# A change to a kernel

A Trainium2 kernel in raw Bass. Each change is traced through the code before it is run; then its result is given, and at the end why.

## The inputs

The reference program's inputs, by name, type and shape:

~~~text
L0_attn_x: float32 [4, 1024, 128]
L0_attn_wq: float32 [128, 128]
L0_attn_w_down: float32 [128, 64]
L0_attn_wk_up: float32 [64, 128]
L0_attn_wv_up: float32 [64, 128]
L0_attn_wo: float32 [128, 128]
L0_ffn_gate_w: float32 [8, 128]
L0_ffn_w1: float32 [8, 128, 128]
L0_ffn_b1: float32 [8, 128]
L0_ffn_w2: float32 [8, 128, 128]
L0_ffn_b2: float32 [8, 128]
L0_ffn_w3: float32 [8, 128, 128]
L0_ffn_b3: float32 [8, 128]
L0_ffn_sw1: float32 [256, 128]
L0_ffn_sw2: float32 [256, 128]
L0_ffn_sw3: float32 [128, 256]
L1_attn_fc1_w: float32 [128, 128]
L1_attn_fc1_b: float32 [128]
L1_attn_in_proj_w: float32 [512, 128]
L1_attn_conv_w: float32 [256, 4]
L1_attn_conv_b: float32 [256]
L1_attn_x_proj_w: float32 [40, 256]
L1_attn_dt_proj_w: float32 [256, 8]
L1_attn_dt_proj_b: float32 [256]
L1_attn_A_log: float32 [256, 16]
L1_attn_D: float32 [256]
L1_attn_out_proj_w: float32 [128, 256]
L1_attn_fc2_w: float32 [128, 128]
L1_attn_fc2_b: float32 [128]
L1_ffn_gate_w: float32 [8, 128]
L1_ffn_lb_bias: float32 [8]
L1_ffn_expert_gate_w: float32 [8, 64, 128]
L1_ffn_expert_up_w: float32 [8, 64, 128]
L1_ffn_expert_down_w: float32 [8, 128, 64]
L1_ffn_shared_gate_w: float32 [128, 128]
L1_ffn_shared_up_w: float32 [128, 128]
L1_ffn_shared_down_w: float32 [128, 128]
~~~

## The kernel

This version passes the check below. Parts that the changes do not touch are left out, as marked.

~~~python
from contextlib import ExitStack
import numpy as np
import concourse.bass as bass
from concourse import mybir
F32 = mybir.dt.float32
BF16 = mybir.dt.bfloat16
ALU = mybir.AluOpType
ACT = mybir.ActivationFunctionType
AX = mybir.AxisListType
P = 128
E = 128
B, T = 4, 1024
N = B * T
NT = N // P
CH = 512
NCH = N // CH
TPC = CH // P
CPB = T // CH
BANK = 512
H, D = 16, 8
GH = 4
# ... lines 22 to 28 left out
MASKED = -1e30
# ... lines 30 to 34 left out
    def __init__(self, eng, sem, base=0):
        self.eng, self.sem, self.base, self.n = eng, sem, base, 0
# ... lines 37 to 48 left out
    def tensor(self, name, shape, source, dt=F32):
        t = self.ctx.enter_context(self.nc.sbuf_tensor(f"{self.tag}_{name}", shape, dt))
        self.to(t[:, :, :] if len(shape) == 3 else t[:, :], source)
        return t
# ... lines 53 to 59 left out
def norm_transpose(nc, g, visit, loads=(), load_x=False, route=None):
    with ExitStack() as ctx:
        sb = lambda name, shape, dt=F32: ctx.enter_context(nc.sbuf_tensor(f"norm{visit}_{name}", shape, dt))
        sem = lambda name: ctx.enter_context(nc.semaphore(f"norm{visit}_{name}"))
        X, xnT, PS, ident, stats = g.X, g.xnT, g.PS, g.ident, g.stats
# ... lines 65 to 68 left out
        half, stat_steps, rstd_ready, normed, transposed, stored = g.half, g.stat_steps, g.rstd_ready, g.normed, g.transposed, g.stored
# ... lines 70 to 75 left out
        x_loaded = [sem(f"x_loaded{b}") for b in range(B)] if load_x else []
        block = ctx.enter_context(nc.Block())
        @block.sync
        def _(sp):
            if load_x:
                x_tiles = g.x_dram.rearrange("b (n p) e -> p (b n) e", p=P)
                for b in range(B):
                    sp.dma_start(X[:, b * NT // B:(b + 1) * NT // B, :], x_tiles[:, b * NT // B:(b + 1) * NT // B, :]).then_inc(x_loaded[b], 16)
                for dst, name in ((g.ident, "ident"), (g.identb, "identb")):
                    sp.dma_start(dst[:, :], g.w[name]).then_inc(g.consts_loaded, 16)
            for group in loads:
                for dst, src in group.pairs:
                    sp.dma_start(dst, src).then_inc(group.loaded, 16)
        @block.gpsimd
        def _(pool):
            if load_x:
                pool.memset(half[:, :], -0.5).then_inc(half_set, 1)
                pool.wait_ge(half_set, 1)
            pool.wait_ge(stat_steps, steps_before + STAT_STEPS)
            for c in range(NCH):
                tiles = slice(c * TPC, (c + 1) * TPC)
                pool.tensor_tensor(rstd[:, tiles], tmp[:, 3, tiles], half[:, tiles], ALU.pow).then_inc(rstd_ready, 1)
# ... lines 98 to 157 left out
        def _(act):
            act.preload_act_table(ACT.Copy)
            with act.Fori(0, NCH // TURNS) as i:
                for k in range(TURNS):
                    c = TURNS * i + k
                    act.wait_ge(transposed, credits_before + TURNS + c + 1)
                    act.activation(xnT[:, bass.ds(c * CH, CH)], PS[:, k, :], ACT.Copy).then_inc(stored, 1)
            act.wait_ge(stored, credits_before + TURNS + NCH)
def make_globals(nc, ctx, w, out):
    sb = lambda name, shape, dt=F32: ctx.enter_context(nc.sbuf_tensor(name, shape, dt))
# ... lines 168 to 171 left out
    g.xnT = sb("xnT", [P, N])
    g.ident, g.identb = sb("ident_sb", [P, P]), sb("identb_sb", [P, P], BF16)
    g.half = sb("half", [P, NT])
    g.PS = ctx.enter_context(nc.psum_tensor("PS", [P, 8, BANK], F32))
    g.stat_steps, g.rstd_ready, g.normed, g.transposed, g.stored = (
        ctx.enter_context(nc.semaphore(name)) for name in ("norm_steps", "rstd_ready", "normed", "transposed", "stored"))
    g.consts_loaded = ctx.enter_context(nc.semaphore("consts_loaded"))
# ... lines 179 to 184 stand in the diff
NJ = T // P
VW = 32
def qkv_loads(nc, ctx, g):
# ... lines 188 to 191 left out
    q.cos, q.sin = (q.tensor(n, [P, T], g.w[n]) for n in ("cos", "sin"))
    return q
def project_qkv(nc, g, q):
    with ExitStack() as ctx:
        sb = lambda name, shape, dt=F32: ctx.enter_context(nc.sbuf_tensor(f"qkv_{name}", shape, dt))
        sem = lambda name: ctx.enter_context(nc.semaphore(f"qkv_{name}"))
        xnT, PS = g.xnT, g.PS
        w_down, wq, wq_swap, wk, wk_swap, wv, cos, sin = q.w_down, q.wq, q.wq_swap, q.wk, q.wk_swap, q.wv, q.cos, q.sin
# ... lines 200 to 203 left out
        lat_done, lat_stored, qk_done, swap_done, v_done, v_stored = map(sem, (
            "lat_done", "lat_stored", "qk_done", "swap_done", "v_done", "v_stored"))
        cos_taken, swap_taken, rotated, rest_ready = map(sem, ("cos_taken", "swap_taken", "rotated", "rest_ready"))
        part_ready = [sem(f"part_ready{part}") for part in range(3)]
        written = [sem(f"written{k}") for k in range(2)]
        block = ctx.enter_context(nc.Block())
        WRITES = 2 * 3 * 16
        @block.sync
        def _(sp):
            for k in range(2):
                sp.sem_inc(written[k], WRITES)
            with sp.Fori(0, B) as b:
                for k in range(CPB):
                    for part in range(3):
                        sp.wait_ge(part_ready[part], part // 2 + CPB * b + k + 1)
                        for which in range(2):
                            sp.dma_start(g.qk_parts[which, part, bass.ds(b * H // GH, H // GH), :, :, k * CH:(k + 1) * CH].rearrange("g d h t -> (g d h) t"),
                                         parts[:, k, part, which, :]).then_inc(written[k], 16)
            for k in range(2):
                sp.wait_ge(written[k], WRITES + B * WRITES)
# ... lines 224 to 244 left out
        def _(dve):
# ... lines 246 to 248 left out
            def rotate(c, k, before):
# ... lines 250 to 252 left out
                dve.tensor_tensor(by_cos[:, :, :], PS[:, 2 * k:2 * k + 2, :], table(cos), ALU.mult).then_inc(cos_taken, 1)
                dve.wait_ge(swap_done, c + 1)
                dve.tensor_tensor(by_sin[:, :, :], PS[:, 4:6, :], table(sin), ALU.mult).then_inc(swap_taken, 1)
# ... lines 256 to 258 left out
                dve.tensor_tensor(rot[:, k, :, :], by_cos[:, :, :], by_sin[:, :, :], ALU.add).then_inc(rotated, 1)
# ... lines 260 to 271 left out
        def _(pool):
            pool.sem_inc(part_ready[2], 1)
            with pool.Fori(0, B) as b:
                for k in range(CPB):
                    c = CPB * b + k
                    pool.wait_ge(part_ready[0], c + 1)
                    pool.wait_ge(part_ready[2], c + 1)
                    pool.tensor_tensor(rest[:, :, :], rot[:, k, :, :], parts[:, k, 0, :, :], ALU.subtract).then_inc(rest_ready, 1)
        @block.scalar
        def _(act):
            act.preload_act_table(ACT.Copy)
            def latent(c, k, reused):
# ... lines 284 to 286 left out
                act.activation(latT[:, k, :], PS[0:LAT, 6, :], ACT.Copy).then_inc(lat_stored, 1)
# ... lines 288 to 307 left out
def runs(which):
    found = []
    for term, pair in enumerate(SPLITS):
        if term > 0 and SPLITS[term - 1][which] == pair[which]:
            part, first, n = found.pop()
# ... lines 313 to 318 left out
EARLY = (B - 1) * H
RING = 3
NU = 5 * GH
# ... lines 322 to 332 left out
NM = len(MAXIMA)
# ... lines 334 to 339 left out
def attend(nc, g):
    with ExitStack() as ctx:
        sb = lambda name, shape, dt=F32: ctx.enter_context(nc.sbuf_tensor(f"att_{name}", shape, dt))
        sem = lambda name: ctx.enter_context(nc.semaphore(f"att_{name}"))
        PS = g.PS
# ... lines 345 to 355 left out
        sums = sb("sums", [2 * EARLY, CH])
# ... lines 357 to 365 left out
        block = ctx.enter_context(nc.Block())
# ... lines 367 to 372 left out
        def body(group):
            def run(eng):
                group(eng, 0, True, False, False)
                with eng.Fori(1, NG - 2) as i:
                    group(eng, i, False, False, False)
                group(eng, NG - 2, False, True, False)
                group(eng, NG - 1, False, True, True)
            return run
# ... lines 381 to 491 left out
        def _(act):
# ... lines 493 to 506 left out
            def group(act, i, first, late, last):
                for n in range(NU):
# ... lines 509 to 520 left out
                    act.activation(prob[:, n % NP_SLOTS, 0:width], scores_bank(n)[:, 0:width], ACT.Exp,
                                   scale=float(D) ** -0.5).then_inc(exp_done, 1)
# ... lines 523 to 525 left out
        def _(pe):
# ... lines 527 to 581 left out
            def group(pe, i, first, late, last):
                count = 0 if last else TURN if late else GH * NM
                base = LEAD + GH * NM * i
                for n in range(NU):
# ... lines 586 to 588 left out
                    banks = [k for k in range(n * GH * NM // NU, (n + 1) * GH * NM // NU) if k < count]
# ... lines 590 to 620 left out
def attention_out(nc, g, e):
    with ExitStack() as ctx:
        sb = lambda name, shape, dt=F32: ctx.enter_context(nc.sbuf_tensor(f"ao_{name}", shape, dt))
        sem = lambda name: ctx.enter_context(nc.semaphore(f"ao_{name}"))
        X, PS = g.X, g.PS
# ... lines 626 to 634 left out
        block = ctx.enter_context(nc.Block())
        @block.sync
        def _(sp):
            sp.sem_inc(divided, 2)
            sp.dma_start(wo[:, :], g.w["wo"]).then_inc(w_in, 16)
            def load(b):
                for k in range(CPB):
                    sp.wait_ge(divided, CPB * b + k + 1)
                    heads, tokens = bass.ds(b * H, H), slice(k * CH, (k + 1) * CH)
                    sp.dma_start(num[:, k, :], g.heads[heads, 0:D, tokens]).then_inc(heads_in[k], 16)
                    sp.dma_start(inv[:, k, :], g.inverses[heads, :, tokens].to_broadcast([H, D, CH])).then_inc(heads_in[k], 16)
            load(0)
            sp.dma_start(inverse[:, :], g.heads[EARLY:, D, :].rearrange("i (k t) -> i k t", k=CPB)).then_inc(sums_in, 16)
            with sp.Fori(1, B - 1) as b:
                load(b)
            sp.wait_ge(inverse_out, 16)
            load(B - 1)
            for dst, src in e.pairs:
                sp.dma_start(dst, src).then_inc(e.loaded, 16)
        @block.scalar
        def _(act):
            act.dma_start(b3[:, :], g.w["b3_rows"]).then_inc(b3_in, 16)
            act.dma_start(part_of_row[:, :], g.w["part_of_row"]).then_inc(b3_in, 16)
            for dst, src in e.route.pairs:
                act.dma_start(dst, src).then_inc(e.route.loaded, 16)
            act.preload_act_table(ACT.Copy)
            act.wait_ge(b3_in, 32)
            act.activation(b3_part[:, 0, :], b3[:, :], ACT.Copy).then_inc(b3_rounded, 1)
            act.wait_ge(b3_steps, 1)
            act.activation(b3_part[:, 1, :], b3_rest[:, :], ACT.Copy).then_inc(b3_rounded, 1)
            act.wait_ge(inverted, 1)
            act.dma_start(g.inverses[EARLY:, :, :].rearrange("i a (k t) -> i (a k) t", k=CPB), inverse[:, :]).then_inc(inverse_out, 16)
            act.wait_ge(b3_steps, 2)
            for part in range(3):
                act.activation(b3_part[:, part, :], b3_part[:, part, :], ACT.Identity, scale=part_of_row[:, part:part + 1]).then_inc(b3_picked, 1)
        @block.gpsimd
        def _(pool):
            steps = Steps(pool, b3_steps)
            pool.wait_ge(b3_rounded, 1)
            steps.mark(pool.tensor_tensor(b3_rest[:, :], b3[:, :], b3_part[:, 0, :], ALU.subtract))
            pool.wait_ge(b3_rounded, 2)
            steps.mark(pool.tensor_tensor(b3_part[:, 2, :], b3_rest[:, :], b3_part[:, 1, :], ALU.subtract))
            pool.wait_ge(b3_picked, 3)
            steps.done(pool.tensor_tensor(b3_part[:, 0, :], b3_part[:, 0, :], b3_part[:, 1, :], ALU.add))
            steps.done(pool.tensor_tensor(e.b3_rows[:, :, :].rearrange("r e h -> r (e h)"), b3_part[:, 0, :], b3_part[:, 2, :], ALU.add))
        @block.vector
        def _(dve):
# ... lines 682 to 686 left out
            def add(c, k):
                dve.wait_ge(mixed, 2 + c + 1)
                x = X[:, bass.ds(c * TPC, TPC), :]
                dve.tensor_tensor(x, x, PS[:, k, :].rearrange("p (j e) -> p j e", e=E), ALU.add).then_inc(added, 1)
# ... lines 691 to 709 left out
        def _(pe):
            pe.wait_ge(w_in, 16)
            pe.sem_inc(added, 2)
            with pe.Fori(0, B) as b:
                for k in range(CPB):
                    c = CPB * b + k
                    pe.wait_ge(divided, 2 + c + 1)
                    pe.wait_ge(added, c + 1)
                    for j in range(TPC):
                        last = pe.matmul(PS[:, k, j * P:(j + 1) * P], headT[:, k, j * P:(j + 1) * P], wo[:, :], start=True, stop=True)
                    last.then_inc(mixed, 1)
# ... lines 721 to 728 left out
    e.sel = e.tensor("sel", [GROWS, NE, P], g.w["sel_gate"], BF16)
# ... lines 730 to 732 left out
def route_first(nc, g, w):
    with ExitStack() as ctx:
        sb = lambda name, shape, dt=F32: ctx.enter_context(nc.sbuf_tensor(f"r0_{name}", shape, dt))
        sem = lambda name: ctx.enter_context(nc.semaphore(f"r0_{name}"))
        xnT, PS = g.xnT, g.PS
# ... lines 738 to 742 left out
        block = ctx.enter_context(nc.Block())
        SOFTMAX = 2
        @block.tensor
        def _(pe):
            pe.wait_ge(dve_steps, ROUTE_STEPS)
            for n in range(NT):
                last = pe.transpose(turned_bank(PS, n, GROWS), by_token[:, n, :], g.identb[:, :])
                if n % 8 == 7:
                    last.then_inc(turned, 1)
        @block.scalar
        def _(act):
            act.preload_act_table(ACT.Exp)
            act.wait_ge(dve_steps, SOFTMAX)
            act.activation(s[:, :, :], tmp[:, :, :], ACT.Exp).then_inc(exp_done, 1)
            for q in range(NT // 8):
                act.wait_ge(turned, q + 1)
                act.activation(w.gT[0:GROWS, q * 8 * P:(q + 1) * 8 * P], PS[0:GROWS, 1 + q, :].bitcast(BF16), ACT.Copy).then_inc(stored, 1)
            act.wait_ge(stored, NT // 8)
# ... lines 761 to 785 left out
def first_ffn(nc, g, w):
    with ExitStack() as ctx:
        sb = lambda name, shape, dt=F32: ctx.enter_context(nc.sbuf_tensor(f"f0_{name}", shape, dt))
        sem = lambda name: ctx.enter_context(nc.semaphore(f"f0_{name}"))
        X, xnT, PS, gT, b3_rows = g.X, g.xnT, g.PS, w.gT, w.b3_rows
        w1, w2, w3, b1, b2, sw1, sw2, sw3, sel = w.w1, w.w2, w.w3, w.b1, w.b2, w.sw1, w.sw2, w.sw3, w.sel
# ... lines 792 to 797 left out
        x2_done, prod_ready, summed, hid_ready, out_done, added, stats_ready = map(sem, (
            "x2_done", "prod_ready", "summed", "hid_ready", "out_done", "added", "stats_ready"))
        block = ctx.enter_context(nc.Block())
        GATE, UP, X3, X2, OUT = 0, 2, 4, 6, 7
        NS = NE + NSH
# ... lines 803 to 819 left out
        def _(pool):
            pool.sem_inc(summed, 1)
            def chunk(c, k):
                for e in range(1, NE):
                    pool.wait_ge(summed, (NE - 1) * c + e)
                    pool.wait_ge(prod_ready, 2 + NE * c + e + 1)
                    pool.tensor_tensor(yT[:, k, :], yT[:, k, :], prod[:, e % 2, :], ALU.add).then_inc(summed, 1)
            chunks(pool, chunk)
# ... lines 828 to 846 left out
        def _(dve):
# ... lines 848 to 852 left out
            def finish(c):
                dve.wait_ge(out_done, 2 + c + 1)
                x = X[:, bass.ds(c * TPC, TPC), :]
                dve.tensor_tensor(x, x, PS[:, OUT, :].rearrange("p (j e) -> p j e", e=E), ALU.add).then_inc(added, 1)
# ... lines 857 to 861 left out
            def chunk(c, k, before):
                def gated(e):
                    dve.wait_ge(gate_done, NE * c + e + 1)
                    dve.wait_ge(x3_done, 1 + NS * c + e)
                    dve.tensor_tensor(xm[:, e % 2, :], xnT[:, bass.ds(c * CH, CH)], PS[:, GATE + e % 2, :], ALU.mult).then_inc(xm_ready, 1)
                def product(e):
# ... lines 868 to 870 left out
                    else:
                        dve.wait_ge(summed, 1 + (NE - 1) * c + max(e - 2, 0))
                    dve.wait_ge(x2_done, 1 + NE * c + e + 1)
                    dve.scalar_tensor_tensor(yT[:, k, :] if e == 0 else prod[:, e % 2, :], PS[:, X2, :], b2[:, e:e + 1], x3s[:, e % 2, :],
                                             ALU.add, ALU.mult).then_inc(prod_ready, 1)
                def shared(t):
# ... lines 877 to 880 left out
                    dve.tensor_tensor(hid[:, k, t, :], h[:, s % 2, :], PS[:, X3 + s % 2, :], ALU.mult).then_inc(hid_ready, 1)
# ... lines 882 to 899 left out
        def _(pe):
# ... lines 901 to 905 left out
            def finish(c, k):
                pe.wait_ge(added, 1 + c)
                pe.wait_ge(hid_ready, 1 + NSH * (c + 1))
                pe.wait_ge(summed, 1 + (NE - 1) * (c + 1))
                for j in range(TPC):
                    tokens, out = slice(j * P, (j + 1) * P), PS[:, OUT, j * P:(j + 1) * P]
# ... lines 912 to 915 left out
            def chunk(c, k, before):
                x = xnT[:, bass.ds(c * CH, CH)]
                gates = gT[0:GROWS, bass.ds(c * CH, CH)]
                def gate(e):
                    pe.wait_ge(xm_ready, NE * c + e + 1)
                    pe.matmul(PS[:, GATE + e % 2, :], sel[:, e, :], gates, start=True, stop=True).then_inc(gate_done, 1)
# ... lines 922 to 952 left out
def attention(nc, g, q):
    with nc.sbuf_tensor("V", [P, B * 4, T // P, 32], F32) as g.V:
        project_qkv(nc, g, q)
# ... lines 956 to 961 stand in the diff
    sb = lambda name, shape, dt=F32: ctx.enter_context(nc.sbuf_tensor(f"m_{name}", shape, dt))
    m = Loads(nc, ctx, "m_w")
    m.fc1, m.in_proj = m.tensor("fc1", [P, P], g.w["fc1"]), m.tensor("in_proj", [P, 2 * DI, P], g.w["in_proj"])
    m.fc1_b = m.tensor("fc1_b", [P, 1], g.w["fc1_b"])
    m.conv_w, m.conv_b = m.tensor("conv_w", [P, DI, KC], g.w["conv_w"]), m.tensor("conv_b", [P, DI], g.w["conv_b"])
    m.x_proj = m.tensor("x_proj", [P, DI, 2 * NS + R], g.w["x_proj"])
    m.dt_proj = sb("dt_proj", [2 * NS + R, DI, P])
    m.to(m.dt_proj[2 * NS:, :, :], g.w["dt_proj"])
# ... lines 970 to 976 stand in the diff
    m.bc = sb("bc", [6 * NS, N], BF16)
    m.a = sb("a", [P, DI, NS])
    return m
def mamba_in(nc, g, m):
    with ExitStack() as ctx:
        sb = lambda name, shape, dt=F32: ctx.enter_context(nc.sbuf_tensor(f"mi_{name}", shape, dt))
        sem = lambda name: ctx.enter_context(nc.semaphore(f"mi_{name}"))
        PS, xnT = g.PS, g.xnT
        fc1, in_proj, x_proj, dt_proj = m.fc1, m.in_proj, m.x_proj, m.dt_proj
        fc1_b, conv_w, conv_b, dt_b, a_log, fc2_b = m.fc1_b, m.conv_w, m.conv_b, m.dt_b, m.a_log, m.fc2_b
        w_in_x, b_in_x = sb("w_in_x", [P, 2 * DI, P]), sb("b_in_x", [P, 2 * DI])
# ... lines 988 to 999 stand in the diff
        block = ctx.enter_context(nc.Block())
        CONV = KC * DI
        X_BANK, Z_BANK, LOW_BANK, DT_BANK = 0, 4, 0, 2
        def ahead(eng, early, late):
            early(0, 0, 0)
            def sequence(b, last):
                for k in range(CPB):
                    c = CPB * b + k
                    if k == 0:
                        early(b, 1, c + 1)
                    elif not last:
                        early(b + 1, 0, c + 1)
                    late(b, k, c)
            with eng.Fori(0, B - 1) as b:
                sequence(b, False)
# ... lines 1015 to 1020 stand in the diff
            pool.wait_ge(m.loaded, m.all)
            pool.tensor_tensor(g.X[:, :, :], g.X[:, :, :], fc2_b[:, :].rearrange("p (a e) -> p a e", a=1).to_broadcast([P, NT, E]),
                               ALU.add).then_inc(pool_seen, 1)
            with pool.Fori(0, B) as b:
                for k in range(CPB):
                    c = CPB * b + k
                    pool.wait_ge(part2_ready, c + 1)
                    pool.wait_ge(rest_ready, 2 + c + 1)
                    pool.sem_inc(pool_seen, 1)
                    pool.tensor_copy(part1[:, k, :], rest[:, k, :]).then_inc(part1_ready, 1)
                    pool.wait_ge(top_ready, 2 + c + 1)
                    pool.wait_ge(soft_steps, 3 * (c + 1))
                    pool.sem_inc(pool_seen, 1)
                    pool.tensor_tensor(m.dt[:, :, tokens(c)], top[:, k, :, :], soft[:, k, :, :], ALU.add).then_inc(dt_ready, 1)
        @block.scalar
        def _(act):
# ... lines 1037 to 1041 left out
            act.activation(w_in_x[:, :, :].rearrange("p a b -> p (a b)"), PS[:, 6, :], ACT.Copy).then_inc(fused_stored, 1)
            act.activation(b_in_x[:, :], PS[:, 7, 0:2 * DI], ACT.Copy).then_inc(fused_stored, 1)
            act.wait_ge(fused_stored, 2)
            def take_x(b, k, c):
                act.wait_ge(x_done, c + 1)
                act.wait_ge(conv_steps, CONV * (c + 1))
                both = lambda turn: PS[:, X_BANK + 2 * turn:X_BANK + 2 * turn + DI, :]
# ... lines 1049 to 1055 left out
            def silus(b, k, c):
                act.wait_ge(z_done, c + 1)
                for half in range(DI):
                    last = act.activation(m.sz[:, half, tokens(c)], PS[:, Z_BANK + 2 * k + half, :], ACT.Silu, bias=b_in_x[:, DI + half:DI + half + 1])
                last.then_inc(z_ready, 1)
                for half in range(DI):
                    act.wait_ge(conv_steps, CONV * (c + 3) - DI + 1 + half)
                    act.activation(m.u[:, half, tokens(c)], conv[:, k, half, :], ACT.Silu, bias=conv_b[:, half:half + 1]).then_inc(u_ready, 1)
            ahead(act, take_x, silus)
            act.preload_act_table_set("natural_log_exp_and_others")
            act.activation(m.a[:, :, :], a_log[:, :, :], ACT.Exp).then_inc(a_steps, 1)
# ... lines 1067 to 1072 stand in the diff
                for half in range(DI):
                    last = act.activation(soft[:, k, half, :], PS[:, DT_BANK + 2 * k + half, :], ACT.Abs, bias=dt_b[:, half:half + 1])
                last.then_inc(soft_steps, 1)
                act.wait_ge(soft_steps, 3 * c + 1)
                act.activation(soft[:, k, :, :], soft[:, k, :, :], ACT.Exp, scale=-1.0).then_inc(soft_steps, 1)
                act.wait_ge(soft_steps, 3 * c + 2)
                act.activation(soft[:, k, :, :], soft[:, k, :, :], ACT.Ln, bias=1.0).then_inc(soft_steps, 1)
            ahead(act, part0, softplus)
        @block.vector
        def _(dve):
# ... lines 1083 to 1086 left out
            with dve.Fori(0, B) as b:
                for k in range(CPB):
# ... lines 1089 to 1091 left out
                    dve.wait_ge(u_ready, DI * (c + 1))
# ... lines 1093 to 1101 left out
            dve.tensor_scalar(m.a[:, :, :], m.a[:, :, :], -1.0, None, ALU.mult).then_inc(a_steps, 1)
            def split(b, k, c):
                dve.wait_ge(low_done, c + 1)
                dve.wait_ge(dt_done, c - 1 + 2)
                dve.tensor_copy(low[2 * NS:, k, :], PS[2 * NS:2 * NS + R, LOW_BANK + k, :]).then_inc(low_ready, 1)
# ... lines 1107 to 1109 left out
                dve.tensor_tensor(rest[:, k, :], PS[0:2 * NS, LOW_BANK + k, :], m.bc[0:2 * NS, tokens(c)], ALU.subtract).then_inc(rest_ready, 1)
            def join(b, k, c):
# ... lines 1112 to 1120 left out
                dve.tensor_tensor(m.bc[4 * NS:6 * NS, tokens(c)], rest[:, k, :], part1[:, k, :], ALU.subtract).then_inc(part2_ready, 1)
# ... lines 1122 to 1126 left out
        def _(pe):
            pe.sem_inc(u_ready, 2 * DI)
# ... lines 1129 to 1139 left out
            with pe.Fori(0, B) as b:
                for k in range(CPB):
# ... lines 1142 to 1147 left out
                    for half in range(DI):
                        last = pe.matmul(PS[:, Z_BANK + 2 * k + half, :], w_in_x[:, DI + half, :], xnT[:, tokens(c)], start=True, stop=True)
                    last.then_inc(z_done, 1)
            pe.wait_ge(u_ready, DI * (2 + NCH))
            def low_rank(b, k, c):
                pe.wait_ge(rest_ready, c + 1)
                for half in range(DI):
                    last = pe.matmul(PS[0:2 * NS + R, LOW_BANK + k, :], x_proj[:, half, :], m.u[:, half, tokens(c)], start=half == 0, stop=half == DI - 1)
# ... lines 1156 to 1162 left out
            ahead(pe, low_rank, project_dt)
def mamba_scan(nc, g, m):
    with ExitStack() as ctx:
        sb = lambda name, shape, dt=F32: ctx.enter_context(nc.sbuf_tensor(f"ms_{name}", shape, dt))
        sem = lambda name: ctx.enter_context(nc.semaphore(f"ms_{name}"))
# ... lines 1168 to 1236 stand in the diff
            dve.sem_inc(scanned, 2 * DI)
            for signal in (h_input, u_ready):
                dve.sem_inc(signal, 1)
# ... lines 1240 to 1269 stand in the diff
            after(B - 1)
# ... lines 1271 to 1282 stand in the diff
        sb = lambda name, shape, dt=F32: ctx.enter_context(nc.sbuf_tensor(f"mo_{name}", shape, dt))
        sem = lambda name: ctx.enter_context(nc.semaphore(f"mo_{name}"))
        X, PS = g.X, g.PS
# ... lines 1286 to 1288 left out
        fused, w_ready, y_ready, mixed, added, stats_ready = map(sem, ("fused", "w_ready", "y_ready", "mixed", "added", "stats_ready"))
        block = ctx.enter_context(nc.Block())
        @block.tensor
        def _(pe):
# ... lines 1293 to 1298 left out
            with pe.Fori(0, NCH // 2) as i:
# ... lines 1300 to 1309 left out
        def _(act):
            act.wait_ge(fused, 1)
            act.activation(w[:, :, :].rearrange("p a b -> p (a b)"), PS[:, 2, 0:DI * E], ACT.Copy).then_inc(w_ready, 1)
        @block.vector
        def _(dve):
            dve.sem_inc(mixed, 2)
            def gate(c, k):
                dve.wait_ge(mixed, c + 1)
                for half in range(DI):
                    tokens = bass.ds(c * CH, CH)
                    dve.tensor_tensor(y[:, k, half, :], m.u[:, half, tokens], m.sz[:, half, tokens], ALU.mult).then_inc(y_ready, 1)
            def add(c, k):
                dve.wait_ge(mixed, 2 + c + 1)
                x = X[:, bass.ds(c * TPC, TPC), :]
                dve.tensor_tensor(x, x, PS[:, k, :].rearrange("p (j e) -> p j e", e=E), ALU.add).then_inc(added, 1)
# ... lines 1325 to 1350 left out
    e.sel = e.tensor("sel", [GROWS, PAIRS, P], g.w["sel_mask"], BF16)
# ... lines 1352 to 1354 left out
def route_second(nc, g, w):
    with ExitStack() as ctx:
        sb = lambda name, shape, dt=F32: ctx.enter_context(nc.sbuf_tensor(f"r1_{name}", shape, dt))
        sem = lambda name: ctx.enter_context(nc.semaphore(f"r1_{name}"))
        xnT, PS = g.xnT, g.PS
# ... lines 1360 to 1362 left out
        sums, total = sb("sums", [P, 2, NE]), sb("total", [P, 2, NE])
        by_token = sb("by_token", [P, NT, GROWS], BF16)
        set_done, dve_steps, sigmoid_done, mask_ready, sums_ready, totals_done, turned, stored = map(sem, (
            "set_done", "dve_steps", "sigmoid_done", "mask_ready", "sums_ready", "totals_done", "turned", "stored"))
        block = ctx.enter_context(nc.Block())
        @block.gpsimd
        def _(pool):
            pool.memset(by_token[:, :, :], 0.0).then_inc(set_done, 1)
            pool.memset(ones[:, :], 1.0).then_inc(set_done, 1)
        @block.tensor
        def _(pe):
            pe.wait_ge(mask_ready, 1)
            for n in range(NT):
                last = pe.transpose(turned_bank(PS, n, GROWS), by_token[:, n, :], g.identb[:, :])
                if n % 8 == 7:
                    last.then_inc(turned, 1)
            pe.wait_ge(set_done, 2)
            pe.wait_ge(sums_ready, 1)
            pe.matmul(PS[:, 5, 0:2 * NE], ones[:, :], sums[:, :, :].rearrange("p a e -> p (a e)"), start=True, stop=True).then_inc(totals_done, 1)
        @block.scalar
        def _(act):
            act.preload_act_table(ACT.Sigmoid)
            act.wait_ge(dve_steps, 1)
            act.activation(s[:, :, :], tmp[:, :, :], ACT.Sigmoid).then_inc(sigmoid_done, 1)
            for q in range(NT // 8):
                act.wait_ge(turned, q + 1)
                act.activation(w.gT[0:GROWS, q * 8 * P:(q + 1) * 8 * P], PS[0:GROWS, 1 + q, :].bitcast(BF16), ACT.Copy).then_inc(stored, 1)
            act.wait_ge(stored, NT // 8)
# ... lines 1391 to 1416 left out
def second_ffn(nc, g, w):
    with ExitStack() as ctx:
        sb = lambda name, shape, dt=F32: ctx.enter_context(nc.sbuf_tensor(f"f1_{name}", shape, dt))
        sem = lambda name: ctx.enter_context(nc.semaphore(f"f1_{name}"))
        X, xnT, PS = g.X, g.xnT, g.PS
        gate, up, down, sel = w.gate, w.up, w.down, w.sel
# ... lines 1423 to 1426 left out
        block = ctx.enter_context(nc.Block())
        MASK, GATE, UP, OUT = 0, 2, 4, 6
# ... lines 1429 to 1439 left out
        def _(sp):
            out_tiles = g.out.rearrange("b (n p) e -> p (b n) e", p=P)
            with sp.Fori(0, NCH) as c:
                sp.wait_ge(added, 2 + c + 1)
                sp.dma_start(out_tiles[:, bass.ds(c * TPC, TPC), :], X[:, bass.ds(c * TPC, TPC), :]).then_inc(stored, 16)
            sp.wait_ge(stored, 16 * NCH)
        @block.tensor
        def _(pe):
# ... lines 1448 to 1462 left out
            def chunk(c, k, before):
                tokens = bass.ds(c * CH, CH)
                for s in range(SLOTS):
                    q, turn = SLOTS * c + s, (k + s) % 2
                    pe.wait_ge(silu_ready, q + 1)
                    pe.matmul(PS[:, GATE + turn, :], gate[:, s, :], xnT[:, tokens], start=True, stop=True).then_inc(gate_done, 1)
                    pe.wait_ge(weighted_ready, q + 1)
                    pe.matmul(PS[:, UP + turn, :], up[:, s, :], xnT[:, tokens], start=True, stop=True).then_inc(up_done, 1)
                    if s > 0:
                        pe.wait_ge(hid_ready, PAIRS * c + s)
                        pe.matmul(PS[:, MASK + s % 2, :], sel[:, s - 1, :], w.gT[:, tokens], start=True, stop=True).then_inc(mask_done, 1)
# ... lines 1474 to 1478 left out
        def _(act):
            act.preload_act_table(ACT.Silu)
            def chunk(c, k):
                for s in range(SLOTS):
                    q, turn = SLOTS * c + s, (k + s) % 2
                    act.wait_ge(gate_done, q + 1)
                    act.wait_ge(weighted_ready, q + 1)
                    act.activation(sg[:, turn, :], PS[:, GATE + turn, :], ACT.Silu).then_inc(silu_ready, 1)
            chunks(act, chunk)
        @block.vector
        def _(dve):
            def finish(c, k):
                dve.wait_ge(out_done, 2 + c + 1)
                x = X[:, bass.ds(c * TPC, TPC), :]
                dve.tensor_tensor(x, x, PS[:, OUT + k, :].rearrange("p (j e) -> p j e", e=E), ALU.add).then_inc(added, 1)
            def chunk(c, k, before):
                for s in range(SLOTS):
# ... lines 1496 to 1499 left out
                    if s == 0:
                        dve.tensor_tensor(hid[:, k, s, :], sg[:, turn, :], PS[:, UP + turn, :], ALU.mult).then_inc(weighted_ready, 1)
                    else:
                        dve.wait_ge(hid_ready, PAIRS * c + s)
                        dve.scalar_tensor_tensor(weighted[:, s % 2, :], PS[:, UP + turn, :], w.mean_weight[:, s - 1:s], sg[:, turn, :],
                                                 ALU.mult, ALU.mult).then_inc(weighted_ready, 1)
                        dve.wait_ge(weighted_ready, 2 + q + 1)
                        dve.wait_ge(mask_done, PAIRS * c + s)
                        dve.tensor_tensor(hid[:, k, s, :], weighted[:, s % 2, :], PS[:, MASK + s % 2, :], ALU.mult).then_inc(hid_ready, 1)
# ... lines 1509 to 1513 left out
GROUPED = np.arange(E).reshape(H // GH, GH, D).swapaxes(1, 2).reshape(E)
def constants():
    bf16 = mybir.dt.np(BF16)
    inv = 1.0 / 10000.0 ** (np.arange(0, D, 2, dtype=np.float32) / D)
    angle = np.outer(np.arange(T, dtype=np.float32), inv)
    cos, sin = (np.repeat(f(angle).T.astype(np.float32), 2, axis=0) for f in (np.cos, np.sin))
    sin[0::2] *= -1
    page = np.arange(T) // PAGE
    pages = np.arange(NPAGE)[:, None]
    page_k = np.concatenate([pages == page, np.ones((3, T), bool)]).astype(bf16)
    page_q = np.where(pages > page, MASKED, 0.0).astype(bf16)
    rows = np.arange(GROWS)
    sel_gate = np.zeros((GROWS, NE, P), np.float32)
    for r in range(3 * NE):
        sel_gate[r, r % NE] = 1
# ... lines 1529 to 1542 stand in the diff
    swap = np.arange(E) ^ 1
    b3_rows = np.zeros((GROWS, NE, P), np.float32)
    for r in range(3 * NE, 6 * NE):
        b3_rows[r, r % NE] = a["L0_ffn_b3"][r % NE]
    blocks = lambda w: w.T.reshape(w.shape[1] // P, P, w.shape[0]).transpose(1, 0, 2)
    halves = lambda w: w.reshape((DI, P) + w.shape[1:]).swapaxes(0, 1)
    with_shared = lambda name, pairs: np.concatenate([a[name].T[:, None], pairs.reshape(P, PAIRS, P)], axis=1)
    return dict(
        wq=a["L0_attn_wq"][:, GROUPED], wq_swap=a["L0_attn_wq"][:, swap[GROUPED]], w_down=a["L0_attn_w_down"], wk=a["L0_attn_wk_up"][:, GROUPED],
        wk_swap=a["L0_attn_wk_up"][:, swap[GROUPED]], wv=a["L0_attn_wv_up"], wo=a["L0_attn_wo"],
        gate0=a["L0_ffn_gate_w"].T, b3_rows=b3_rows.reshape(GROWS, NE * P),
        w1=a["L0_ffn_w1"].transpose(2, 0, 1), w2=a["L0_ffn_w2"].transpose(2, 0, 1), w3=a["L0_ffn_w3"].transpose(2, 0, 1),
        b1=a["L0_ffn_b1"].T, b2=a["L0_ffn_b2"].T,
        sw1=a["L0_ffn_sw1"].T.reshape(P, NSH, P), sw2=a["L0_ffn_sw2"].T.reshape(P, NSH, P), sw3=blocks(a["L0_ffn_sw3"]),
        fc1=a["L1_attn_fc1_w"], in_proj=a["L1_attn_in_proj_w"].T.reshape(P, 2 * DI, P), fc1_b=a["L1_attn_fc1_b"].reshape(P, 1),
        x_proj=blocks(np.concatenate([a["L1_attn_x_proj_w"][R:], a["L1_attn_x_proj_w"][:R]])),
        dt_proj=a["L1_attn_dt_proj_w"].T.reshape(R, DI, P), conv_w=halves(a["L1_attn_conv_w"]), conv_b=halves(a["L1_attn_conv_b"]),
# ... lines 1560 to 1602 left out
~~~

## The check

Each version is built for the chip and then run in the instruction-level simulator with its race detector on. The run must end, and the outputs must be finite and agree with the reference within bounds. A version can fail by a data race, a semaphore race, a deadlock, NaN or inf, wrong values, a read of memory that it has not written, or a refusal by the build. The simulator fills memory that was never written with NaN and refuses most reads of bytes that still belong to an earlier tile.

## Change 1, to the kernel above

~~~diff
--- before.py
+++ after.py
@@ -179,6 +179,7 @@
     g.qk_parts = nc.dram_tensor("qk_parts_dram", [2, 3, NG, D, GH, T], BF16).ap()
     g.heads = nc.dram_tensor("heads_dram", [B * H, 2 * D, T], F32).ap()
     g.inverses = nc.dram_tensor("inverses_dram", [B * H, 1, T], F32).ap()
+    g.c_rows = nc.dram_tensor("c_rows_dram", [16, N], F32).ap()
     return g
 SPLITS = [(0, 2), (0, 1), (0, 0), (1, 0), (2, 0), (1, 1)]
 LAT = E // 2
@@ -956,6 +957,7 @@
         attend(nc, g)
 DI = 2
 NS = 16
+C_RING = 4
 KC = 4
 R = 8
 def mamba_loads(nc, ctx, g):
@@ -970,7 +972,7 @@
     m.dt_b = m.tensor("dt_b", [P, DI], g.w["dt_b"])
     m.a_log, m.d = m.tensor("a_log", [P, DI, NS], g.w["a_log"]), m.tensor("d", [P, DI], g.w["d"])
     m.fc2_b = m.tensor("fc2_b", [P, E], g.w["fc2_b"].to_broadcast([P, E]))
-    m.sel_b, m.sel_c = (m.tensor(n, [6 * NS, NS, P], g.w[n], BF16) for n in ("sel_b", "sel_c"))
+    m.sel_b = m.tensor("sel_b", [6 * NS, NS, P], g.w["sel_b"], BF16)
     m.last = Loads(nc, ctx, "mo_w")
     m.out_proj, m.fc2 = m.last.tensor("out_proj", [P, DI, P], g.w["out_proj"]), m.last.tensor("fc2", [P, E], g.w["fc2"])
     m.u, m.sz, m.dt = sb("u", [P, DI, N]), sb("sz", [P, DI, N]), sb("dt", [P, DI, N])
@@ -988,12 +990,15 @@
         xc = sb("xc", [P, 2, DI, KC - 1 + CH])
         conv = sb("conv", [P, 2, DI, CH])
         low = sb("low", [2 * NS + R, 2, CH])
+        bc_whole = sb("bc_whole", [2 * NS, 2, CH])
         rest = sb("rest", [2 * NS, 2, CH])
         part1 = sb("part1", [2 * NS, 2, CH], BF16)
         soft, top = conv, xc[:, :, :, KC - 1:]
         pad_set, fused, fused_stored, x_done, z_done, xc_ready, z_ready, conv_steps, u_ready = map(sem, (
             "pad_set", "fused", "fused_stored", "x_done", "z_done", "xc_ready", "z_ready", "conv_steps", "u_ready"))
         pool_seen = sem("pool_seen")
+        whole_ready = sem("whole_ready")
+        c_written = [sem(f"c_written{k}") for k in range(2)]
         low_done, part0_ready, low_ready, rest_ready, part1_ready, part2_ready, dt_done, top_ready, soft_steps, dt_ready, a_steps = map(sem, (
             "low_done", "part0_ready", "low_ready", "rest_ready", "part1_ready", "part2_ready", "dt_done", "top_ready",
             "soft_steps", "dt_ready", "a_steps"))
@@ -1015,6 +1020,17 @@
             sequence(B - 1, True)
         def tokens(c):
             return bass.ds(c * CH, CH)
+        @block.sync
+        def _(sp):
+            for k in range(2):
+                sp.sem_inc(c_written[k], 16)
+            with sp.Fori(0, B) as b:
+                for k in range(CPB):
+                    c = CPB * b + k
+                    sp.wait_ge(whole_ready, c + 1)
+                    sp.dma_start(g.c_rows[:, tokens(c)], bc_whole[NS:2 * NS, k, :]).then_inc(c_written[k], 16)
+            for k in range(2):
+                sp.wait_ge(c_written[k], 16 + 16 * B)
         @block.gpsimd
         def _(pool):
             pool.memset(xc[:, 0, :, 0:KC - 1], 0.0).then_inc(pad_set, 1)
@@ -1067,6 +1083,8 @@
             def part0(b, k, c):
                 act.wait_ge(low_done, c + 1)
                 act.activation(m.bc[0:2 * NS, tokens(c)], PS[0:2 * NS, LOW_BANK + k, :], ACT.Copy).then_inc(part0_ready, 1)
+                act.wait_ge(c_written[k], 16 * b + 16)
+                act.activation(bc_whole[:, k, :], PS[0:2 * NS, LOW_BANK + k, :], ACT.Copy).then_inc(whole_ready, 1)
             def softplus(b, k, c):
                 act.wait_ge(dt_done, 2 + c + 1)
                 act.wait_ge(dt_ready, c + 1)
@@ -1168,69 +1186,75 @@
         PS = g.PS
         h = g.xnT[:, :].rearrange("p (k d t) -> p k d t", k=2, d=DI)
         dtu, decay = sb("dtu", [P, DI, T]), sb("decay", [P, 2, DI, T])
-        c_rows, ch = sb("c_rows", [P, 2, T]), sb("ch", [P, DI, T])
-        b_spread, c_spread, c_copied, decay_ready, dtu_ready, h_input, scanned, ch_ready, summed, u_ready = map(sem, (
-            "b_spread", "c_spread", "c_copied", "decay_ready", "dtu_ready", "h_input", "scanned", "ch_ready", "summed", "u_ready"))
+        c_rows, ch = sb("c_rows", [P, C_RING, T]), sb("ch", [P, DI, T])
+        b_spread, decay_ready, dtu_ready, h_input, scanned, ch_ready, summed, u_ready = map(sem, (
+            "b_spread", "decay_ready", "dtu_ready", "h_input", "scanned", "ch_ready", "summed", "u_ready"))
+        c_in = [sem(f"c_in{r}") for r in range(C_RING)]
         block = ctx.enter_context(nc.Block())
-        B_BANK, C_BANK, Y_BANK = 0, 2, 4
+        X_BANK, Y_BANK = 0, 4
         def states(eng, body):
             with eng.Fori(0, B) as b:
-                with eng.Fori(0, NS // 2) as i:
-                    for k in range(2):
-                        body(b, 2 * i + k, NS * b + 2 * i + k, k)
+                with eng.Fori(0, NS // C_RING) as i:
+                    for r in range(C_RING):
+                        body(b, i, r, C_RING * i + r, NS * b + C_RING * i + r)
         def sequence(b):
             return bass.ds(b * T, T)
-        def banks(first):
-            return PS[:, first:first + 2, :].rearrange("p k t -> p (k t)")
+        def inputs(half):
+            return PS[:, X_BANK + 2 * half:X_BANK + 2 * half + 2, :].rearrange("p k t -> p (k t)")
+        def sums(half):
+            return PS[:, Y_BANK + 2 * half:Y_BANK + 2 * half + 2, :].rearrange("p k t -> p (k t)")
+        @block.sync
+        def _(sp):
+            def body(b, i, r, n, s):
+                sp.wait_ge(ch_ready, DI * (s + 1))
+                sp.dma_start(c_rows[:, r, :], g.c_rows[bass.ds(n, 1), sequence(b)].to_broadcast([P, T])).then_inc(c_in[r], 16)
+            states(sp, body)
         @block.tensor
         def _(pe):
-            pe.sem_inc(ch_ready, 2 * DI)
+            pe.sem_inc(ch_ready, C_RING * DI)
             pe.sem_inc(summed, DI)
-            def spread(b, n, s):
-                pe.wait_ge(h_input, 1 + DI * s)
+            def spread(b, n, s, half):
+                pe.wait_ge(scanned, DI + DI * s + half + 1)
                 for q in range(CPB):
-                    last = pe.matmul(PS[:, B_BANK + q, :], m.sel_b[:, n, :] if isinstance(n, int) else m.sel_b[:, bass.ds(n, 1), :],
+                    last = pe.matmul(PS[:, X_BANK + 2 * half + q, :], m.sel_b[:, n, :] if isinstance(n, int) else m.sel_b[:, bass.ds(n, 1), :],
                                      m.bc[:, bass.ds(b * T + q * CH, CH)], start=True, stop=True)
                 last.then_inc(b_spread, 1)
-                pe.wait_ge(c_copied, 1 + s)
-                for q in range(CPB):
-                    last = pe.matmul(PS[:, C_BANK + q, :], m.sel_c[:, n, :] if isinstance(n, int) else m.sel_c[:, bass.ds(n, 1), :],
-                                     m.bc[:, bass.ds(b * T + q * CH, CH)], start=True, stop=True)
-                last.then_inc(c_spread, 1)
             def add(s, half, first=False, final=False):
-                pe.wait_ge(ch_ready, 2 * DI + DI * s + half + 1)
+                pe.wait_ge(ch_ready, C_RING * DI + DI * s + half + 1)
                 for q in range(CPB):
                     last = pe.matmul(PS[:, Y_BANK + 2 * half + q, :], g.ident[:, :], ch[:, half, q * CH:(q + 1) * CH], start=first, stop=final)
                 last.then_inc(summed, 1)
-            def state(b, n, ahead, first=False, final=False):
+            def state(b, n, ahead, first=False, final=False, start=False):
                 s = NS * b + n
+                if ahead:
+                    spread(*ahead, s + 1, 0)
+                if not start:
+                    add(s - 1, 1, n == 1 if isinstance(n, int) else False, first)
+                if ahead:
+                    spread(*ahead, s + 1, 1)
+                if first:
+                    pe.wait_ge(u_ready, 1 + DI * b)
                 add(s, 0, first, final)
-                if ahead:
-                    spread(*ahead, s + 2)
-                add(s, 1, first, final)
-            def whole(b, last):
-                pe.wait_ge(u_ready, 1 + DI * b)
-                state(b, 0, (b, 2), first=True)
-                with pe.Fori(1, NS - 2) as n:
-                    state(b, n, (b, n + 2))
-                state(b, NS - 2, None if last else (b + 1, 0))
-                state(b, NS - 1, None if last else (b + 1, 1), final=True)
-            spread(0, 0, 0)
-            spread(0, 1, 1)
-            with pe.Fori(0, B - 1) as b:
-                whole(b, False)
-            whole(B - 1, True)
+            def whole(b, start, last):
+                state(b, 0, (b, 1), first=True, start=start)
+                state(b, 1, (b, 2))
+                with pe.Fori(2, NS - 1) as n:
+                    state(b, n, (b, n + 1))
+                state(b, NS - 1, None if last else (b + 1, 0), final=True)
+            for half in range(DI):
+                spread(0, 0, 0, half)
+            whole(0, True, False)
+            with pe.Fori(1, B - 1) as b:
+                whole(b, False, False)
+            whole(B - 1, False, True)
+            add(NS * B - 1, 1, final=True)
         @block.scalar
         def _(act):
             act.preload_act_table(ACT.Exp)
-            act.sem_inc(c_copied, 1)
-            def body(b, n, s, k):
+            def body(b, i, r, n, s):
                 for half in range(DI):
                     act.wait_ge(scanned, DI * s + half + 1)
-                    act.activation(decay[:, k, half, :], m.dt[:, half, sequence(b)], ACT.Exp, scale=m.a[:, half, bass.ds(n, 1)]).then_inc(decay_ready, 1)
-                act.wait_ge(c_spread, s + 1)
-                act.wait_ge(ch_ready, DI * (s + 1))
-                act.activation(c_rows[:, k, :], banks(C_BANK), ACT.Copy).then_inc(c_copied, 1)
+                    act.activation(decay[:, r % 2, half, :], m.dt[:, half, sequence(b)], ACT.Exp, scale=m.a[:, half, bass.ds(n, 1)]).then_inc(decay_ready, 1)
             states(act, body)
         @block.vector
         def _(dve):
@@ -1240,30 +1264,30 @@
             def before(b):
                 dve.wait_ge(h_input, 1 + DI * NS * b)
                 dve.tensor_tensor(dtu[:, :, :], m.dt[:, :, sequence(b)], m.u[:, :, sequence(b)], ALU.mult).then_inc(dtu_ready, 1)
-            def body(b, n, s, k):
+            def body(b, s, k):
                 dve.wait_ge(dtu_ready, b + 1)
-                dve.wait_ge(b_spread, s + 1)
                 for half in range(DI):
-                    dve.wait_ge(ch_ready, DI * s + half + 1)
-                    dve.tensor_tensor(h[:, k, half, :], dtu[:, half, :], banks(B_BANK), ALU.mult).then_inc(h_input, 1)
+                    dve.wait_ge(b_spread, DI * s + half + 1)
+                    dve.tensor_tensor(inputs(half), dtu[:, half, :], inputs(half), ALU.mult).then_inc(h_input, 1)
                 for half in range(DI):
+                    dve.wait_ge(ch_ready, C_RING * DI + DI * (s - 2) + half + 1)
                     dve.wait_ge(decay_ready, DI * s + half + 1)
                     dve.wait_ge(h_input, 1 + DI * s + half + 1)
-                    dve.tensor_tensor_scan(h[:, k, half, :], decay[:, k, half, :], h[:, k, half, :], 0.0, ALU.mult, ALU.add).then_inc(scanned, 1)
+                    dve.tensor_tensor_scan(h[:, k, half, :], decay[:, k, half, :], inputs(half), 0.0, ALU.mult, ALU.add).then_inc(scanned, 1)
             def after(b):
                 for half in range(DI):
                     u = m.u[:, half, sequence(b)]
                     dve.wait_ge(summed, DI + DI * (NS * b + NS - 1) + half + 1)
-                    dve.scalar_tensor_tensor(u, u, m.d[:, half:half + 1], banks(Y_BANK + 2 * half), ALU.mult, ALU.add).then_inc(u_ready, 1)
+                    dve.scalar_tensor_tensor(u, u, m.d[:, half:half + 1], sums(half), ALU.mult, ALU.add).then_inc(u_ready, 1)
             def whole(b, first):
                 before(b)
-                body(b, 0, NS * b, 0)
+                body(b, NS * b, 0)
                 if not first:
                     after(b - 1)
-                body(b, 1, NS * b + 1, 1)
+                body(b, NS * b + 1, 1)
                 with dve.Fori(1, NS // 2) as i:
                     for k in range(2):
-                        body(b, 2 * i + k, NS * b + 2 * i + k, k)
+                        body(b, NS * b + 2 * i + k, k)
             whole(0, True)
             with dve.Fori(1, B) as b:
                 whole(b, False)
@@ -1271,12 +1295,12 @@
             dve.wait_ge(u_ready, 1 + DI * B)
         @block.gpsimd
         def _(pool):
-            def body(b, n, s, k):
-                pool.wait_ge(c_copied, 1 + s + 1)
+            def body(b, i, r, n, s):
+                pool.wait_ge(c_in[r], 16 * (NS // C_RING * b + i + 1))
                 for half in range(DI):
                     pool.wait_ge(scanned, 2 * DI + DI * s + half + 1)
                     pool.wait_ge(summed, DI * s + half + 1)
-                    pool.tensor_tensor(ch[:, half, :], h[:, k, half, :], c_rows[:, k, :], ALU.mult).then_inc(ch_ready, 1)
+                    pool.tensor_tensor(ch[:, half, :], h[:, r % 2, half, :], c_rows[:, r, :], ALU.mult).then_inc(ch_ready, 1)
             states(pool, body)
 def mamba_out(nc, g, m):
     with ExitStack() as ctx:
@@ -1529,14 +1553,13 @@
     part_of_row = np.zeros((GROWS, 3), np.float32)
     for r in range(3 * NE, 6 * NE):
         part_of_row[r, r // NE - 3] = 1
-    sel = np.zeros((2, 6 * NS, NS, P), np.float32)
-    for which in range(2):
-        for n in range(NS):
-            sel[which, which * NS + n::2 * NS, n] = 1
+    sel_b = np.zeros((6 * NS, NS, P), np.float32)
+    for n in range(NS):
+        sel_b[n::2 * NS, n] = 1
     sel_mask = np.zeros((GROWS, PAIRS, P), np.float32)
     for e in range(NE):
         sel_mask[e, e // 2, e % 2 * I2:(e % 2 + 1) * I2] = 1
-    return dict(sel_mask=sel_mask.astype(bf16), sel_b=sel[0].astype(bf16), sel_c=sel[1].astype(bf16), cos=np.tile(cos, (H, 1))[GROUPED], sin=np.tile(sin, (H, 1))[GROUPED], page_q=page_q, page_k=page_k,
+    return dict(sel_mask=sel_mask.astype(bf16), sel_b=sel_b.astype(bf16), cos=np.tile(cos, (H, 1))[GROUPED], sin=np.tile(sin, (H, 1))[GROUPED], page_q=page_q, page_k=page_k,
                 ident=np.eye(P, dtype=np.float32), identb=np.eye(P).astype(bf16),
                 rank=np.tile(np.arange(NE, 0, -1, dtype=np.float32), (P, 1)), sel_gate=sel_gate.astype(bf16), part_of_row=part_of_row)
 def layouts(a):
~~~

### Trace

1. The hunks, in order.
 - `make_globals`: new DRAM tensor `g.c_rows`, [16, N] F32.
 - Constants: `C_RING = 4`.
 - `mamba_loads`: `sel_c` goes, `sel_b` stays.
 - `mamba_in` allocations: `bc_whole` [32, 2, 512] F32, semaphores `whole_ready` and `c_written[0..1]`.
 - `mamba_in` SP block: DMA from `bc_whole[16:32, k]` to `g.c_rows`.
 - `part0` on ACT: a second PSUM read of bank `LOW_BANK + k`, partitions 0:32, into `bc_whole`.
 - `mamba_scan`: `c_rows` becomes a ring of 4 filled by DMA; `X_BANK` 0-3 hold both halves' scan inputs; Y stays at 4-7; `c_spread` and `c_copied` go; waits on PE, ACT, DVE and Pool are rewritten.
 - `constants`: `sel_b` is built alone.

2. `g.c_rows` content. x_proj puts its B and C rows first, so rows 0:16 of the product are B and 16:32 are C. `bc_whole[NS:2 * NS, k, :]` is C, and `g.c_rows[:, tokens(c)]` is [16, 512] on both sides. The DMA source starts at partition 16, which is fine for a DMA. `sel_b[n::2*NS, n]` sets rows n, n+32, n+64, the same as the old `sel[0]`. These close.

3. The `c_written` handshake. SP adds 16 to each at the start. ACT at c=0 (b=0, k=0) waits for 16 and passes; at c=2 (b=1, k=0) it waits for 32, which needs the DMA of c=0 in full. At c=6 it waits for 64. Each `c_written[k]` has one DMA in flight, because the next DMA on k waits on `whole_ready`, which follows ACT's wait. The end waits for 16 + 64 = 80 on each, so DRAM is written before the scan block. `bc_whole` reuse is closed by `act.wait_ge(c_written[k], 16 * b + 16)`.

4. Who holds PSUM bank `LOW_BANK + k` until the new read ends? The order on ACT is now: Copy to `m.bc` with `part0_ready` +1, wait on `c_written`, Copy to `bc_whole` with `whole_ready` +1. The only printed waiter on `whole_ready` is SP. The name is new, so no unchanged line can wait on it.

5. First neighbour: DVE. `split` ends with `dve.tensor_tensor(rest[:, k, :], PS[0:2 * NS, LOW_BANK + k, :], m.bc[0:2 * NS, tokens(c)], ALU.subtract)`. It needs `m.bc` and therefore `part0_ready`; the wait itself is in the omitted lines before it. Once that increment has arrived, DVE reads partitions 0:32 of bank 0 (c=0). ACT's second Copy reads the same partitions 0:32 of the same bank, with its first wait already met by the initial 16. Nothing orders the two.

 The earlier pair was apart: DVE's `low[2 * NS:...]` copy reads partitions 32:40, another quadrant from ACT's 0:32, and the subtract came after ACT's read. The Trainium skill's PSUM page says that ScalarE and VectorE on one bank and one 32-partition quadrant at once raise a collision, reads against reads included. So the new read meets DVE's read in the same bank and quadrant, both released at nearly the same moment.

6. Second neighbour: PE. `low_rank(c)` waits `pe.wait_ge(rest_ready, c + 1)`. Pool's `rest_ready, 2 + c + 1` shows a base of 2, so `low_rank(2)` needs 3, the subtract of chunk 0. That subtract follows `part0_ready` of chunk 0, not `whole_ready`. `low_rank(2)` then writes `PS[0:2 * NS + R, LOW_BANK + 0, :]`, the bank that ACT's second Copy for chunk 0 may still be reading.

 Could `project_dt(0)`, which stands before `low_rank(2)` on PE, supply the order? The `ahead` order on ACT is part0(0), part0(1), softplus(0), part0(2). Its wait lines are omitted; a product needs `low_ready` of its chunk and the DT banks of two chunks earlier, and neither comes from an ACT instruction after the Copy of chunk 0. In a middle trip, c=4, `low_rank(6)` follows `project_dt(4)`; freeing its DT banks needs softplus(2), which ACT issues before part0(4). No printed edge runs from the `bc_whole` Copy to the overwrite. From c=2 the Copy can also be held back by the `c_written` wait while `rest_ready` already stands, which widens the gap. This is a write against an unordered read.

7. The scan's PE and DVE counts. `scanned` has base 4. `spread` for s+1, half 0, waits 2 + 2(s+1) + 1 = 2s + 5, the scan of (s, 0), so the X banks are free. For s=0 the wait is 3, met by the base. DVE at s=2 waits `ch_ready` 8 + 0 + 1 = 9, Pool's product (0, 0), before overwriting slot `k=0` of `h`. At s=0 it waits 5, below the base 8.

 `add(s - 1, 1, n == 1, first)` in state(b, 1) starts half 1 of Y, and in state(b, 0) it finishes the previous sequence. DVE's `after(b - 1)` comes after `body(b, NS * b, 0)`, whose scans release PE's `spread` ahead of that add. No cycle appears.

8. The C ring. SP at s=4 waits 10 = 8 + 2, both products of state 0, before slot 0 is refilled. Pool waits 16(4b + i + 1) on `c_in[r]`, reached by that slot's one DMA: 16 at the first trip, 16·16 = 256 at b=3, i=3. `decay[:, r % 2]` matches DVE's `k`, because 4i + r and r have the same parity. ACT's wait `DI * s + half + 1` at s=2 is 5, the scan (0, 0). These close.

9. Operands. DVE's product writes fp32 in place into PSUM with one PSUM input, and the scan has one PSUM input, `inputs(half)`. Pool reads only `h` and `c_rows`, both SBUF. The ones in `g.ident` and the bf16 `sel_b` keep their earlier uses. `mamba_in` grows 4 KiB per partition and loses the 4 KiB of `sel_c`; the scan grows 4 KiB net, and the full total cannot be formed from the printed lines.

10. Weighing. The scan rewrite traces clean. The fault lies earlier, in `part0`: the added PSUM read stands after the increment that used to mean ACT was done with the bank. DVE's subtract runs into it at the first chunk, and PE's refill two chunks later is not ordered behind it. The forecast is a data race on the LOW bank. The remaining doubt is whether an omitted wait happens to order it.

Verdict before the run: it fails with a data race (chance of passing: 8 in 100).

### Result

The version failed with a data race.

~~~text
PsumBankConflict: PSUM bank conflict (core 0): DVE READ(PS) and the earlier Activation READ(PS) both use PSUM bank 0, partitions 0-31, and nothing orders them: the earlier instruction is Activation instruction #650 and engine DVE is only synchronized with Activation instructions through #649.
Prior Instruction I-6025 : ACT Activation wait:S[mi_c_written0]>=16 out=[dt.float32@mi_bc_whole_set:[[1024, 32], [1, 512]]] in=[dt.float32@PS_set:[[4096, 32], [1, 512]], 0, 1, 0] func=ActivationFunctionType.Copy  update:S[mi_whole_ready]++1
Current Instruction I-6220 : DVE TensorTensor wait:S[mi_part2_ready]>=1 out=[dt.float32@mi_rest_set:[[1024, 32], [1, 512]]] in=[dt.float32@PS_set:[[4096, 32], [1, 512]], dt.bfloat16@m_bc_set:[[4096, 32], [1, 512]]] op=AluOpType.subtract  update:S[mi_rest_ready]++1
~~~

## Trying a fix

Step 5 found this: Activation #650 is the `bc_whole` Copy, #649 is likely the `m.bc` Copy that raises `part0_ready`, and I-6220 is the subtract. The `part0_ready` increment must cover both bank reads; running the `bc_whole` Copy first does that, and also closes step 6.

~~~diff
--- before.py
+++ after.py
@@ -1083,7 +1083,7 @@
             def part0(b, k, c):
                 act.wait_ge(low_done, c + 1)
-                act.activation(m.bc[0:2 * NS, tokens(c)], PS[0:2 * NS, LOW_BANK + k, :], ACT.Copy).then_inc(part0_ready, 1)
                 act.wait_ge(c_written[k], 16 * b + 16)
                 act.activation(bc_whole[:, k, :], PS[0:2 * NS, LOW_BANK + k, :], ACT.Copy).then_inc(whole_ready, 1)
+                act.activation(m.bc[0:2 * NS, tokens(c)], PS[0:2 * NS, LOW_BANK + k, :], ACT.Copy).then_inc(part0_ready, 1)
             def softplus(b, k, c):
                 act.wait_ge(dt_done, 2 + c + 1)
~~~

ACT completes in order, so `part0_ready` now follows both reads, and `rest_ready` carries that order to PE's refill. The moved `c_written` wait needs only the DMA of two chunks earlier, so it closes no cycle; no count or space total changes. The remaining risk is in the scan, which the failed run never reached: its semaphore counts and in-place PSUM products trace clean but are untested. Chance of passing: 86 in 100.

The patched version passed the check.

The run confirms that `part0_ready` on the later Copy orders both bank reads before DVE's subtract, and it raised nothing in the scan; the patched version was not run on a chip. The patch cures the fault. The `m.bc` Copy now also stands behind the `c_written` wait. A wait for `whole_ready` at `c + 1` before DVE's subtract would order the two reads as well; that was not run.

## Why change 1 failed

The rule that decides is from the Trainium skill's PSUM page: two engines must not touch one bank and 32-partition quadrant at the same time. Before the change, `part0` had one read of the bank, and `part0_ready` rose when it ended.

A chip would be harmed if the reads overlap: the skill measured ScalarE-read with VectorE-read raising `PSUM_COLLISION`, with status 1004 and mostly wrong data for the readers.

The trace in hindsight. Step 5 decided it. Steps 5 and 6 leaned on left-out lines, DVE's wait on `part0_ready` and `project_dt`; the message settles the first, showing that DVE's order behind Activation stopped short of the added read. The write race of step 6, `low_rank(2)` against the `bc_whole` Copy, was not run to a report; the patched version does not have it, since `rest_ready` there follows both reads. The passing run, which leaves the scan rewrite untouched, bears out steps 7 and 8 on counts in the simulator, and shows that the space sum left open in step 9 fits the build.

To carry over. When a second read of a PSUM bank is added on an engine, check whether it stands after the increment that releases the bank to another engine's reads or writes. A read against a read in one bank and quadrant counts.
